# A change to a kernel

A Trainium2 kernel in Tile for eight cores. Each change is traced through the code before it is run; then its result is given, and at the end why.

## The inputs

From the reference program:

~~~python
kernel_name = 'mk_vit_tower_d1_tok_img768_r4_74b2d3'
~~~

The reference program's inputs, by name, type and shape, before any split over the cores:

~~~text
x: bfloat16 [128, 3, 128, 128]
L0_tok_conv_w: bfloat16 [196, 3, 3, 3]
L0_tok_conv_b: bfloat16 [196]
L0_tok_score_w: bfloat16 [3]
L0_tok_embed_w: bfloat16 [3, 192]
L0_tok_embed_b: bfloat16 [192]
L0_attn_Wq: bfloat16 [192, 256]
L0_attn_Wk: bfloat16 [192, 256]
L0_attn_Wv: bfloat16 [192, 256]
L0_attn_Wo: bfloat16 [256, 192]
L0_attn_Wg: bfloat16 [192, 192]
L0_ffn_router_w: bfloat16 [8, 192]
L0_ffn_router_b: bfloat16 [8]
L0_ffn_expert_w: bfloat16 [8, 192, 192]
L0_ffn_expert_b: bfloat16 [8, 192]
~~~

## The kernel

This version passes the check below.

~~~python
import ml_dtypes
import numpy as np
import concourse.bass as bass
import concourse.tile as tile
from concourse import mybir
F32 = mybir.dt.float32
BF = mybir.dt.bfloat16
F16 = mybir.dt.float16
ALU = mybir.AluOpType
AF = mybir.ActivationFunctionType
AX = mybir.AxisListType
PSUM = bass.MemoryType.PSUM
DRAM = bass.MemoryType.DRAM
NI = 16
S = 196
D = 192
HI = 34
LO = 6
TT = 98
W = 130
PL = W * W
NPX = 16384.0
CR = 1.5 * 2.0 ** 23
U16 = mybir.dt.uint16
QS = 2.0 ** 16
CB = 1.5 * 2.0 ** 24
CDD = 2.0 ** 24
I32 = mybir.dt.int32
GRP = 2
SMAX = 60.0
TG = 14
def input_shard_spec():
    return {"x": (("core_a", "core_b", "hbm"), None, None, None)}
def kernel(tc, ins, outs):
    nc = tc.nc
    out = outs[0]
    V, A, G, PE, SP = nc.vector, nc.scalar, nc.gpsimd, nc.tensor, nc.sync
    from contextlib import ExitStack
    with ExitStack() as es:
        cp = es.enter_context(tc.tile_pool(name="const", bufs=1))
        sp = es.enter_context(tc.tile_pool(name="work", bufs=2))
        ep_ = es.enter_context(tc.tile_pool(name="evp", bufs=1))
        hp = es.enter_context(tc.tile_pool(name="hpool", bufs=3))
        rlp = es.enter_context(tc.tile_pool(name="rlp", bufs=5))
        sm = es.enter_context(tc.tile_pool(name="small", bufs=3))
        pl = es.enter_context(tc.tile_pool(name="plog", bufs=3, space=PSUM))
        pld = es.enter_context(tc.tile_pool(name="plogd", bufs=2, space=PSUM))
        pa = es.enter_context(tc.tile_pool(name="pacc", bufs=1, space=PSUM))
        pm = es.enter_context(tc.tile_pool(name="pmisc", bufs=2, space=PSUM))
        dp = es.enter_context(tc.tile_pool(name="dram", bufs=1, space=DRAM))
        def psm(shape, dt=F32, name="pm"):
            return pm.tile(shape, dt, name=name, tag="pm")
        ctab = np.zeros((128, 998), np.float32)
        ctab[:, 802:998] = np.arange(S)[None, :]
        ctab[:, 0:128] = np.eye(128)
        ctab[0:98, 128:226] = (np.arange(98)[:, None] <= np.arange(98)[None, :])
        ctab[:, 226:260] = (HI - 1 - np.arange(HI))[None, :]
        ctab[:, 260:266] = (LO - 1 - np.arange(LO))[None, :]
        r_ = np.arange(128) % 32
        ctab[:, 566:572] = (r_[:, None] % LO == np.arange(LO)[None, :]) & (r_ < 5 * LO)[:, None]
        ctab[:, 268] = (r_ >= 3 * LO) & (r_ < 4 * LO)
        ctab[:, 269] = (r_ >= 4 * LO) & (r_ < 5 * LO)
        for v in range(3):
            ctab[:, 572 + v] = (r_ >= v * LO) & (r_ < (v + 1) * LO)
        p_ = np.arange(128) % 64
        ctab[:, 576:704] = 1.0
        ctab[:, 270] = (p_ < 63)
        ctab[:, 271] = (p_ == 63)
        one_row = (p_ == 63)[:, None]
        ctab[:, 272:370] = np.where(one_row, -CB, 0.0)
        ctab[:, 370:468] = np.where(one_row, (97 - np.arange(98) - 48)[None, :] / 128.0, 0.0)
        ctab[:, 468:566] = np.where(one_row, CB, 0.0)
        ctab[:, 704:802] = np.where(one_row, CDD, 0.0)
        seltab = np.zeros((8, 8 * 97), np.float32)
        for e in range(8):
            seltab[e, e * 97:(e + 1) * 97] = 1.0
        ct_d = nc.inline_tensor(ctab, name="ctab_k")
        sl_d = nc.inline_tensor(seltab, name="seltab_k")
        ct = cp.tile([128, 998], F32, name="ct")
        SP.dma_start(ct[:], ct_d[:, :])
        cw = cp.tile([98, 2, 28], BF, name="cw")
        A.dma_start(cw[:, :, 0:27], ins["L0_tok_conv_w"].rearrange("(j p) c a b -> p j (c a b)", p=98))
        A.dma_start(cw[:, :, 27:28], ins["L0_tok_conv_b"].rearrange("(j p o) -> p j o", p=98, o=1))
        scw = cp.tile([128, 3], BF, name="scw")
        A.dma_start(scw[:], ins["L0_tok_score_w"].rearrange("(o c) -> o c", o=1).to_broadcast([128, 3]))
        xall = cp.tile([128, NI, 3, W], BF, name="xall")
        NIM = 2
        im = [cp.tile([128, 64 * W], BF, name=f"im{k}") for k in range(NIM)]
        xp = [dp.tile([3, PL], BF, name=f"xp{k}") for k in range(NI)]
        zrow = cp.tile([3, 2, W], BF, name="zrow")
        V.memset(zrow[:], 0.0)
        V.memset(xall[:, :, :, 0:1], 0.0)
        V.memset(xall[:, :, :, 129:130], 0.0)
        on_d = nc.inline_tensor(np.ones((5, 64 * W), ml_dtypes.bfloat16), name="ones_k")
        for k in range(NIM):
            for g in range(4):
                A.dma_start(im[k][32 * g + 27:32 * g + 32, :], on_d[:, :])
        def load_x(i0, i1):
            for c in range(3):
                SP.dma_start(xall[:, i0:i1, c, 1:129], ins["x"][i0:i1, c].rearrange("i y x -> y i x"))
        load_x(0, 1)
        load_x(1, 4)
        load_x(4, NI)
        def load_image(i):
            load_im(xp[i], xall[:, i], im[i % NIM])
        def load_im(xpad, xsrc, t):
            p3 = xpad[:].rearrange("c (y x) -> c y x", x=W)
            SP.dma_start(p3[:, 0:130:129, :], zrow[:])
            SP.dma_start(p3[:, 1:129, :].rearrange("c y x -> y c x"), xsrc)
            for hh in range(2):
                for k in range(2):
                    for c in range(3):
                        src = bass.AP(xpad[:].tensor, xpad[:].offset + c * PL + 64 * hh * W, [[W, 3], [1, 3], [1, 64 * W - 2]])
                        q0 = 64 * hh + 32 * k + 9 * c
                        SP.dma_start(t[q0:q0 + 9, 0:64 * W - 2], src)
        load_image(0)
        slf = cp.tile([8, 776], F32, name="slf")
        SP.dma_start(slf[:], sl_d[:, :])
        ident = cp.tile([128, 128], BF, name="ident")
        V.tensor_copy(ident[:], ct[:, 0:128])
        nbias = cp.tile([128, 1], F32, name="nbias")
        V.memset(nbias[:], 1.0 - CDD)
        T34 = cp.tile([128, 2, 5, 98], BF, name="T34")
        V.tensor_copy(T34[:], ct[:, 272:468].rearrange("p (a c) -> p a c", a=2).unsqueeze(2).to_broadcast([128, 2, 5, 98]))
        W4 = cp.tile([128, S], F32, name="W4")
        V.tensor_copy(W4[:, 0:98], ct[:, 468:566])
        V.tensor_copy(W4[:, 98:196], ct[:, 704:802])
        cps = psm([128, S], name="cps")
        for g in range(4):
            for j in range(2):
                PE.matmul(cps[32 * g:32 * g + 28, j * 98:(j + 1) * 98], cw[:, j, :], ident[0:98, 0:98], start=True, stop=True)
        for g in range(4):
            r0 = slice(32 * g, 32 * g + 28)
            if g % 2 == 0:
                V.tensor_copy(W4[r0, 0:98], cps[r0, 98:196])
                V.tensor_copy(W4[r0, 98:196], cps[r0, 0:98])
            else:
                V.tensor_scalar(out=W4[r0, 98:196], in0=cps[r0, 98:196], scalar1=-1.0, scalar2=None, op0=ALU.mult)
        wsb = sm.tile([98, 2, 2], F32, name="wsb")
        for j in range(2):
            V.tensor_reduce(out=wsb[:, j, 0:1], in_=cw[:, j, 0:27], axis=AX.X, op=ALU.add, apply_absolute_value=True)
            V.tensor_reduce(out=wsb[:, j, 1:2], in_=cw[:, j, 27:28], axis=AX.X, op=ALU.add, apply_absolute_value=True)
        wmx = sm.tile([98, 2], F32, name="wmx")
        V.tensor_tensor(out=wmx[:], in0=wsb[:, 0, :], in1=wsb[:, 1, :], op=ALU.max)
        bw = cp.tile([128, 2], F32, name="bw")
        for k in range(2):
            bps = psm([128, 98], name="bps")
            PE.matmul(bps[:], wmx[:, k:k + 1].to_broadcast([98, 128]), ct[0:98, 0:98], start=True, stop=True)
            V.tensor_reduce(out=bw[:, k:k + 1], in_=bps[:], axis=AX.X, op=ALU.max)
        wtab = [cp.tile([128, S], BF, name=f"wtab{k}") for k in range(2)]
        qsc = cp.tile([128, NI], F32, name="qsc")
        xmx = cp.tile([128, NI], F32, name="xmx")
        def bounds(i0, i1, mx=None):
            n = i1 - i0
            if mx is None:
                mx = sm.tile([128, NI], F32, name="mx")
                V.tensor_reduce(out=mx[:, 0:n], in_=xall[:, i0:i1].rearrange("p i c x -> p i (c x)"), axis=AX.X, op=ALU.max, apply_absolute_value=True)
            mT = psm([NI, 128], name="mT")
            PE.transpose(mT[0:n, :], mx[:, 0:n], ct[:, 0:128])
            gx = sm.tile([NI, 1], F32, name="gx")
            V.tensor_reduce(out=gx[0:n], in_=mT[0:n, :], axis=AX.X, op=ALU.max)
            gd = sm.tile([NI, NI], F32, name="gd")
            V.tensor_scalar(out=gd[0:n, 0:n], in0=ct[0:n, 0:n], scalar1=gx[0:n], scalar2=None, op0=ALU.mult)
            gp = psm([128, NI], name="gpb")
            PE.matmul(gp[:, 0:n], ct[0:n, 576:704], gd[0:n, 0:n], start=True, stop=True)
            V.tensor_copy(xmx[:, i0:i1], gp[:, 0:n])
            q = qsc[:, i0:i1]
            V.tensor_scalar(out=q, in0=xmx[:, i0:i1], scalar1=bw[:, 0:1], scalar2=bw[:, 1:2], op0=ALU.mult, op1=ALU.add)
            V.tensor_scalar(out=q, in0=q, scalar1=1e-30, scalar2=1e30, op0=ALU.max, op1=ALU.min)
            V.tensor_scalar(out=q.bitcast(I32), in0=q.bitcast(I32), scalar1=0x7F800000, scalar2=None, op0=ALU.bitwise_and)
            V.reciprocal(q, q)
            V.tensor_scalar(out=q, in0=q, scalar1=QS, scalar2=None, op0=ALU.mult)
            V.tensor_scalar(out=q, in0=q, scalar1=ct[:, 270:271], scalar2=ct[:, 271:272], op0=ALU.mult, op1=ALU.add)
        def scale_tables(i):
            G.tensor_scalar(out=wtab[i % 2][:], in0=W4[:], scalar1=qsc[:, i:i + 1], scalar2=0.0, op0=ALU.mult, op1=ALU.add)
        bounds(0, 1)
        scale_tables(0)
        idh = cp.tile([128, 128], F16, name="idh")
        V.tensor_copy(idh[:], ct[:, 0:128])
        dscore = cp.tile([128, 3, 128], BF, name="dscore")
        for c in range(3):
            V.tensor_tensor(out=dscore[:, c, :], in0=ident[:], in1=scw[:, c:c + 1].to_broadcast([128, 128]), op=ALU.mult)
        cmask = cp.tile([98, 98], BF, name="cmask")
        V.tensor_copy(cmask[:], ct[0:98, 128:226])
        sel = cp.tile([8, 8, 97], BF, name="sel")
        V.tensor_copy(sel[:], slf[:].rearrange("p (e m) -> p e m", e=8))
        mhalf = cp.tile([128, 2], F32, name="mhalf")
        V.memset(mhalf[:], -0.5)
        wq = cp.tile([96, 2, 256], BF, name="wq")
        wk = cp.tile([96, 2, 256], BF, name="wk")
        wv = cp.tile([96, 2, 256], BF, name="wv")
        wg = cp.tile([96, 2, 192], BF, name="wg")
        wo = cp.tile([128, 2, 192], BF, name="wo")
        A.dma_start(wq[:], ins["L0_attn_Wq"].rearrange("(k p) m -> p k m", p=96))
        A.dma_start(wk[:], ins["L0_attn_Wk"].rearrange("(k p) m -> p k m", p=96))
        A.dma_start(wv[:], ins["L0_attn_Wv"].rearrange("(k p) m -> p k m", p=96))
        A.dma_start(wg[:], ins["L0_attn_Wg"].rearrange("(k p) m -> p k m", p=96))
        A.dma_start(wo[:], ins["L0_attn_Wo"].rearrange("(k p) m -> p k m", p=128))
        rwn = cp.tile([8, 192], BF, name="rwn")
        A.dma_start(rwn[:], ins["L0_ffn_router_w"][:, :])
        wen = cp.tile([96, 16, 192], BF, name="wen")
        A.dma_start(wen[:], ins["L0_ffn_expert_w"].rearrange("e (k p) h -> p (e k) h", p=96))
        hiC = cp.tile([128, HI, 64], BF, name="hiC")
        loC = cp.tile([128, 64, LO], BF, name="loC")
        vlb = [cp.tile([128, 64, 32], BF, name=f"vl{k}") for k in range(2)]
        wo2 = cp.tile([128, 2, 192], BF, name="wo2")
        ebB = cp.tile([98, 192], BF, name="ebB")
        A.dma_start(ebB[:], ins["L0_tok_embed_b"].rearrange("(o d) -> o d", o=1).to_broadcast([98, 192]))
        feb = cp.tile([128, 3, 192], BF, name="feb")
        A.dma_start(feb[:].rearrange("p a d -> p (a d)"), ins["L0_tok_embed_w"].rearrange("(o c) d -> o (c d)", o=1).to_broadcast([128, 576]))
        femb = cp.tile([128, 194], F32, name="femb")
        wr = cp.tile([97, 2, 8], BF, name="wr")
        A.dma_start(wr[96:97, 0, :], ins["L0_ffn_router_b"].rearrange("(o e) -> o e", o=1))
        we = cp.tile([97, 2, 8, 192], BF, name="we")
        A.dma_start(we[96:97, 0, :, :], ins["L0_ffn_expert_b"].rearrange("(o e) d -> o e d", o=1))
        NP2 = 2
        vx = [cp.tile([98, 2, 4, 65], F16, name=f"vx{k}") for k in range(NP2)]
        xT2 = [cp.tile([97, 2, S], F16, name=f"xT2{k}") for k in range(NP2)]
        nsh = cp.tile([128, NI, 128], BF, name="nsh")
        cz = cp.tile([98, NI, 2], F32, name="cz")
        fl = cp.tile([128, 1], I32, name="fl")
        def prep_bound():
            G.memset(nsh[:], 0.0)
            G.memset(cz[:], 1.0)
            mx = sm.tile([128, NI], F32, name="mx")
            for a in range(1, NI, 3):
                V.tensor_reduce(out=mx[:, a:a + 3], in_=xall[:, a:a + 3].rearrange("p i c x -> p i (c x)"), axis=AX.X, op=ALU.max, apply_absolute_value=True)
                yield
            yield
            bounds(1, NI, mx[:, 1:NI])
            sab = sm.tile([128, 1], F32, name="sab")
            V.tensor_reduce(out=sab[:], in_=scw[:], axis=AX.X, op=ALU.add, apply_absolute_value=True)
            fb = sm.tile([128, 1], F32, name="fb")
            V.tensor_reduce(out=fb[:], in_=xmx[:], axis=AX.X, op=ALU.max)
            V.tensor_tensor(out=fb[:], in0=fb[:], in1=sab[:], op=ALU.mult)
            V.tensor_scalar(out=fl[:], in0=fb[:], scalar1=SMAX, scalar2=None, op0=ALU.is_gt)
            yield
        def prep_rest():
            for k in range(2):
                G.memset(vlb[k][:], 0.0)
            G.tensor_copy(hiC[:], ct[:, 226:260].unsqueeze(2).to_broadcast([128, HI, 64]))
            G.tensor_copy(loC[:], ct[:, 260:266].unsqueeze(1).to_broadcast([128, 64, LO]))
            for k in range(NP2):
                G.memset(vx[k][:], 1.0)
                G.memset(xT2[k][:], 1.0)
            G.tensor_scalar(out=wo2[:], in0=wo[:], scalar1=0.5, scalar2=None, op0=ALU.mult)
            yield
            for e in range(8):
                eps_ = yield from pt([96, 2, 192], BF, name="eps")
                for kc in range(2):
                    for dc in range(2):
                        PE.transpose(eps_[:, kc, dc * 96:(dc + 1) * 96], wen[:, e * 2 + dc, kc * 96:(kc + 1) * 96], ident[0:96, 0:96])
                yield
                A.copy(we[0:96, :, e, :], eps_[:])
                rel()
                yield
            rps = yield from pt([96, 2, 8], BF, name="rps")
            for kc in range(2):
                PE.transpose(rps[:, kc, :], rwn[:, kc * 96:(kc + 1) * 96], ident[0:8, 0:8])
            yield
            A.copy(wr[0:96], rps[:])
            rel()
            yield
            V.tensor_scalar(out=femb[:, 0:192], in0=feb[:, 0, :], scalar1=ct[:, 572:573], scalar2=None, op0=ALU.mult)
            for v in range(1, 3):
                V.scalar_tensor_tensor(out=femb[:, 0:192], in0=feb[:, v, :], scalar=ct[:, 572 + v:573 + v], in1=femb[:, 0:192], op0=ALU.mult, op1=ALU.add)
            V.tensor_copy(femb[:, 192:194], ct[:, 268:270])
        def ln_stats(h, pfx):
            st = sm.tile([98, 2, 6], F32, name=pfx + "st")
            mv = sm.tile([98, 2, 2], F32, name=pfx + "mv")
            for t in range(2):
                V.bn_stats(st[:, t, :], h[:, t, :])
                V.bn_aggr(mv[:, t, :], st[:, t, :])
            rs = sm.tile([98, 2], F32, name=pfx + "rs")
            ve = sm.tile([98, 2], F32, name=pfx + "ve")
            V.tensor_scalar(out=ve[:], in0=mv[:, :, 1], scalar1=1e-5, scalar2=None, op0=ALU.add)
            G.tensor_tensor(out=rs[:], in0=ve[:], in1=mhalf[0:98, :], op=ALU.pow)
            return mv, rs
        def ln_nb(mv, rs, pfx):
            nb = sm.tile([98, 2], F32, name=pfx + "nb")
            V.scalar_tensor_tensor(out=nb[:], in0=mv[:, :, 0], scalar=-1.0, in1=rs[:], op0=ALU.mult, op1=ALU.mult)
            return nb
        def ln_apply(h, xn, rs, nb):
            for t in range(2):
                G.tensor_scalar(out=xn[:, t, :], in0=h[:, t, :], scalar1=rs[:, t:t + 1], scalar2=nb[:, t:t + 1], op0=ALU.mult, op1=ALU.add)
        live = [0]
        def pt(shape, dt=F32, name="pm"):
            while live[0] >= 2:
                yield
            live[0] += 1
            return psm(shape, dt, name)
        def rel():
            live[0] -= 1
        st_a, st_b, mines = {}, {}, {}
        def stage_a(i, bufs=None):
            imt, wt_i, mw = bufs or (im[i % NIM], wtab[i % 2], sp.tile([128, 128], F32, name="mw"))
            st_a[i] = mw
            for n in range(13):
                y0, nt = 5 * n, min(5, 64 - 5 * n)
                pd = [pld.tile([128, 5, 98], F32, name="ld") for _ in range(2)]
                pb = [pl.tile([128, 5, 98], F32, name="lb") for _ in range(2)]
                rws = [slice(64 * hh, 64 * hh + 64) for hh in range(2)]
                for q in range(nt):
                    for hh in range(2):
                        y = y0 + q
                        PE.matmul(pd[hh][:, q, :], imt[rws[hh], y * W:y * W + 128], wt_i[rws[hh], 98:196], start=True, stop=True)
                for q in range(nt):
                    for hh in range(2):
                        y = y0 + q
                        PE.matmul(pb[hh][:, q, :], imt[rws[hh], y * W:y * W + 128], wt_i[rws[hh], 0:98], start=(q == 0), stop=False)
                for a in range(2):
                    for hh in range(2):
                        y = y0 + nt - 1
                        PE.matmul(pb[hh][:, 0:nt, :], imt[rws[hh], y * W:y * W + 128], T34[rws[hh], a, 0:nt, :], start=False, stop=(a == 1))
                for hh in range(2):
                    rl = rlp.tile([128, 5, 98], F32, name="rl")
                    A.activation(out=rl[:, 0:nt, :], in_=pd[hh][:, 0:nt, :], func=AF.Relu, bias=nbias[:])
                    for q in range(nt):
                        jk = rlp.tile([128, 98], BF, name="jk")
                        ti = 2 * (y0 + q) + hh
                        V.tensor_tensor_reduce(out=jk[:], in0=pb[hh][:, q, :], in1=rl[:, q, :], scale=1.0, scalar=-3.0e38,
                                               op0=ALU.add, op1=ALU.max, accum_out=mw[:, ti:ti + 1])
                        if q == 2 and hh == 0 and n % 2 == 1:
                            yield
                    yield
        def stage_b(i, hf):
            xt = xall[:, i]
            mw = st_a[i]
            if hf == 0:
                rg = yield from pt([128, 4, 128], name="rg")
                for c in range(3):
                    PE.matmul(rg[:, c, :], xt[:, c, 1:129], ident[:], start=True, stop=True)
                for c in range(3):
                    PE.matmul(rg[:, 3, :], xt[:, c, 1:129], dscore[:, c, :], start=(c == 0), stop=False)
                PE.matmul(rg[:, 3, :], ident[:], nsh[:, i, :], start=False, stop=True)
                yield
                vv = sp.tile([128, 4, 64, 2], BF, name="vv")
                ef = sp.tile([128, 64, 2], F32, name="ef")
                A.activation(out=ef[:], in_=rg[:, 3, :].rearrange("p (g r) -> p r g", g=2), func=AF.Exp)
                yield
                rgs = sp.tile([128, 3, 64, 2], BF, name="rgs")
                A.copy(rgs[:], rg[:, 0:3, :].rearrange("p c (g r) -> p c r g", g=2))
                rel()
                yield
                G.tensor_tensor(out=vv[:, 0:3, :, :], in0=rgs[:], in1=ef[:].unsqueeze(1).to_broadcast([128, 3, 64, 2]), op=ALU.mult)
                G.tensor_scalar(out=vv[:, 3, :, :], in0=ef[:], scalar1=1.0, scalar2=0.0, op0=ALU.mult, op1=ALU.add)
                acc = pa.tile([128, 4 * HI], F32, name="acc")
                st_b[i] = (vv, acc)
                yield
            vv, acc = st_b[i]
            mh = mw[:, 64 * hf:64 * hf + 64]
            t1 = sm.tile([128, 64], F32, name="t1")
            G.tensor_scalar(out=t1[:], in0=mh, scalar1=1.0, scalar2=CR, op0=ALU.mult, op1=ALU.add)
            kk = sm.tile([128, 64], F32, name="kk")
            G.tensor_scalar(out=kk[:], in0=t1[:], scalar1=1.0, scalar2=-CR, op0=ALU.mult, op1=ALU.add)
            wd = sm.tile([128, 64], F32, name="wd")
            G.tensor_tensor(out=wd[:], in0=mh, in1=kk[:], op=ALU.subtract)
            par = sm.tile([128, 64], U16, name="par")
            V.tensor_scalar(out=par[:], in0=t1[:].bitcast(U16).rearrange("p (t k) -> p t k", k=2)[:, :, 0], scalar1=1, scalar2=None, op0=ALU.bitwise_and)
            G.tensor_scalar(out=kk[:], in0=wd[:], scalar1=128.0 / LO, scalar2=(48.0 - 0.5 * (LO - 1)) / LO, op0=ALU.mult, op1=ALU.add)
            hi17 = sm.tile([128, 64], F32, name="hi17")
            G.tensor_scalar(out=hi17[:], in0=kk[:], scalar1=CR, scalar2=CR, op0=ALU.add, op1=ALU.subtract)
            yield
            hb = sm.tile([128, 64], BF, name="hb")
            lb = sm.tile([128, 64], BF, name="lb")
            G.tensor_scalar(out=wd[:], in0=wd[:], scalar1=128.0, scalar2=48.0, op0=ALU.mult, op1=ALU.add)
            V.scalar_tensor_tensor(out=hb[:], in0=par[:], scalar=17.0, in1=hi17[:], op0=ALU.mult, op1=ALU.add)
            V.scalar_tensor_tensor(out=lb[:], in0=hi17[:], scalar=-float(LO), in1=wd[:], op0=ALU.mult, op1=ALU.add)
            yield
            ho = sp.tile([128, HI, 64], BF, name="ho")
            vl = vlb[hf][:, :, 0:30].rearrange("p t (v l) -> p v t l", l=LO)
            V.tensor_tensor(out=vl[:, 4, :, :], in0=lb[:].unsqueeze(2).to_broadcast([128, 64, LO]), in1=loC[:], op=ALU.is_equal)
            V.tensor_tensor(out=ho[:], in0=hb[:].unsqueeze(1).to_broadcast([128, HI, 64]), in1=hiC[:], op=ALU.is_equal)
            yield
            vvf = vv[:].rearrange("p c r g -> p c (r g)")[:, :, 64 * hf:64 * hf + 64]
            for v in range(4):
                G.tensor_tensor(out=vl[:, v, :, :], in0=vl[:, 4, :, :], in1=vvf[:, v, :].unsqueeze(2).to_broadcast([128, 64, LO]), op=ALU.mult)
                yield
            for _ in range(3):
                yield
            vlf = vlb[hf]
            for t4 in range(16):
                PE.matmul(acc[:], vlf[:, 4 * t4:4 * t4 + 4, :].rearrange("p t v -> p (t v)"), ho[:, :, 4 * t4:4 * t4 + 4].rearrange("p h t -> p t h"),
                          start=(hf == 0 and t4 == 0), stop=(hf == 1 and t4 == 15))
                if t4 % 2 == 1:
                    yield
        def stage_c(i):
            acc = st_b[i][1]
            accs = sp.tile([128, HI], F32, name="accs")
            for c in range(4):
                A.copy(accs[32 * c:32 * c + 32, :], acc[32 * c:32 * c + 32, HI * c:HI * c + HI])
            yield
            ax = sp.tile([128, HI, LO], F32, name="ax")
            V.tensor_tensor(out=ax[:], in0=accs[:].unsqueeze(2).to_broadcast([128, HI, LO]),
                            in1=ct[:, 566:572].unsqueeze(1).to_broadcast([128, HI, LO]), op=ALU.mult)
            axf = ax[:].rearrange("p h l -> p (h l)")
            yield
            yield
            F = yield from pt([98, 2, 194], name="F")
            for t in range(2):
                PE.matmul(F[:, t, :], axf[:, 4 + t * 102:4 + t * 102 + 98], femb[:], start=True, stop=True)
            yield
            yield
            dn = sm.tile([98, 2, 1], F32, name="dn")
            pr = sm.tile([98, 2, 1], F32, name="pr")
            V.tensor_scalar(out=dn[:], in0=F[:, :, 193:194], scalar1=-1.0, scalar2=NPX, op0=ALU.mult, op1=ALU.add)
            V.tensor_scalar(out=pr[:], in0=F[:, :, 193:194], scalar1=1.0, scalar2=None, op0=ALU.min)
            V.tensor_tensor(out=dn[:], in0=dn[:], in1=cz[:, i, :].unsqueeze(2), op=ALU.mult)
            V.tensor_tensor(out=dn[:], in0=dn[:], in1=F[:, :, 192:193], op=ALU.add)
            rd = sm.tile([98, 2, 1], F32, name="rd")
            V.reciprocal(rd[:], dn[:])
            yield
            h = hp.tile([98, 2, 192], F32, name="h")
            hp_ = sp.tile([98, 2, 192], F32, name="hp")
            for t in range(2):
                A.activation(out=hp_[:, t, :], in_=F[:, t, 0:192], func=AF.Copy, scale=rd[:, t, :])
            rel()
            yield
            for t in range(2):
                V.scalar_tensor_tensor(out=h[:, t, :], in0=ebB[:], scalar=pr[:, t, :], in1=hp_[:, t, :], op0=ALU.mult, op1=ALU.add)
            mv, rs = ln_stats(h, "a")
            yield
            yield
            yield
            nb = ln_nb(mv, rs, "a")
            yield
            xn = sp.tile([98, 2, 192], F16, name="xn")
            ln_apply(h, xn, rs, nb)
            yield
            yield
            yield
            yield
            xTp = yield from pt([96, 2, S], F16, name="xTp")
            for t in range(2):
                for kc in range(2):
                    PE.transpose(xTp[:, kc, t * 98:(t + 1) * 98], xn[:, t, kc * 96:(kc + 1) * 96], idh[0:98, 0:98])
            yield
            xT = sp.tile([96, 2, S], F16, name="xT")
            A.copy(xT[:], xTp[:])
            rel()
            yield
            yield
            qk = []
            for nm, wt in (("q", wq), ("k", wk)):
                qp = yield from pt([128, 2, S], name=nm + "p")
                for m in range(2):
                    for kc in range(2):
                        PE.matmul(qp[:, m, :], wt[:, kc, m * 128:(m + 1) * 128], xT[:, kc, :], start=(kc == 0), stop=(kc == 1))
                yield
                u = sp.tile([128, 2, S], F32, name=nm + "u")
                A.activation(out=u[:], in_=qp[:], func=AF.Relu, scale=-1.0)
                A.activation(out=u[:], in_=u[:], func=AF.Exp, scale=-1.0)
                yield
                qt = sp.tile([128, 2, S], BF, name=nm + "t")
                V.scalar_tensor_tensor(out=qt[:], in0=qp[:], scalar=0.0, in1=u[:], op0=ALU.max, op1=ALU.add)
                rel()
                yield
                qk.append(qt)
            qT, kT = qk
            vxi = vx[i % NP2]
            vp = yield from pt([98, 2, 256], name="vp")
            for t in range(2):
                for kc in range(2):
                    PE.matmul(vp[:, t, :], xT[:, kc, t * 98:(t + 1) * 98], wv[:, kc, :], start=(kc == 0), stop=(kc == 1))
            yield
            A.copy(vxi[:, :, :, 0:64], vp[:].rearrange("p t (h d) -> p t h d", h=4))
            rel()
            yield
            gp_ = yield from pt([98, 2, 192], name="gp")
            for t in range(2):
                for kc in range(2):
                    PE.matmul(gp_[:, t, :], xT[:, kc, t * 98:(t + 1) * 98], wg[:, kc, :], start=(kc == 0), stop=(kc == 1))
            yield
            tg = hp.tile([98, 2, 192], F16, name="tg")
            A.activation(out=tg[:], in_=gp_[:], func=AF.Tanh, scale=0.5)
            rel()
            yield
            am = sp.tile([98, 4, 3, 98], BF, name="am")
            for hh in range(4):
                ap_ = yield from pt([98, 3, 98], name="ap")
                pr0 = 64 * (hh % 2)
                m = hh // 2
                PE.matmul(ap_[:, 0:2, :].rearrange("p a b -> p (a b)"), kT[pr0:pr0 + 64, m, 0:98], qT[pr0:pr0 + 64, m, :], start=True, stop=True)
                PE.matmul(ap_[:, 2, :], kT[pr0:pr0 + 64, m, 98:196], qT[pr0:pr0 + 64, m, 98:196], start=True, stop=True)
                yield
                A.copy(am[:, hh, :, :], ap_[:])
                rel()
                yield
            yield
            for blk in (0, 2):
                G.tensor_tensor(out=am[:, :, blk, :], in0=am[:, :, blk, :], in1=cmask[:].unsqueeze(1).to_broadcast([98, 4, 98]), op=ALU.mult)
                yield
            yield
            yield
            o = sp.tile([98, 2, 4, 64], F16, name="o")
            for t in range(2):
                nm = yield from pt([98, 4, 65], name="nm")
                for hh in range(4):
                    if t == 0:
                        PE.matmul(nm[:, hh, :], am[:, hh, 0, :], vxi[:, 0, hh, :], start=True, stop=True)
                    else:
                        PE.matmul(nm[:, hh, :], am[:, hh, 1, :], vxi[:, 0, hh, :], start=True, stop=False)
                        PE.matmul(nm[:, hh, :], am[:, hh, 2, :], vxi[:, 1, hh, :], start=False, stop=True)
                yield
                rr = sm.tile([98, 4, 1], F32, name="rr")
                V.tensor_scalar(out=rr[:], in0=nm[:, :, 64:65], scalar1=1e-6, scalar2=None, op0=ALU.max)
                V.reciprocal(rr[:], rr[:])
                yield
                for hh in range(4):
                    A.activation(out=o[:, t, hh, :], in_=nm[:, hh, 0:64], func=AF.Copy, scale=rr[:, hh, :])
                rel()
                yield
            yield
            oTp = yield from pt([128, 2, S], F16, name="oTp")
            of = o[:].rearrange("p t h d -> p t (h d)")
            for t in range(2):
                for m in range(2):
                    PE.transpose(oTp[:, m, t * 98:(t + 1) * 98], of[:, t, m * 128:(m + 1) * 128], idh[0:98, 0:98])
            yield
            oT = sp.tile([128, 2, S], F16, name="oT")
            A.copy(oT[:], oTp[:])
            rel()
            yield
            yield
            ao = yield from pt([98, 2, 192], name="ao")
            for t in range(2):
                for m in range(2):
                    PE.matmul(ao[:, t, :], oT[:, m, t * 98:(t + 1) * 98], wo2[:, m, :], start=(m == 0), stop=(m == 1))
            yield
            ga = sp.tile([98, 2, 192], F32, name="ga")
            V.scalar_tensor_tensor(out=ga[:], in0=tg[:], scalar=1.0, in1=ao[:], op0=ALU.add, op1=ALU.mult)
            rel()
            yield
            h2 = hp.tile([98, 2, 192], F32, name="h2")
            G.tensor_tensor(out=h2[:], in0=h[:], in1=ga[:], op=ALU.add)
            yield
            yield
            yield
            mv, rs = ln_stats(h2, "b")
            yield
            yield
            yield
            nb = ln_nb(mv, rs, "b")
            yield
            xm = sp.tile([98, 2, 192], F16, name="xm")
            ln_apply(h2, xm, rs, nb)
            yield
            yield
            yield
            yield
            xTp2 = yield from pt([96, 2, S], F16, name="xTp2")
            for t in range(2):
                for kc in range(2):
                    PE.transpose(xTp2[:, kc, t * 98:(t + 1) * 98], xm[:, t, kc * 96:(kc + 1) * 96], idh[0:98, 0:98])
            yield
            x2 = xT2[i % NP2]
            A.copy(x2[0:96], xTp2[:])
            rel()
            yield
            yield
            rp = yield from pt([98, 2, 8], name="rp")
            for t in range(2):
                PE.matmul(rp[:, t, :], x2[0:97, 0, t * 98:(t + 1) * 98], wr[0:97, 0, :], start=True, stop=False)
                PE.matmul(rp[:, t, :], x2[0:96, 1, t * 98:(t + 1) * 98], wr[0:96, 1, :], start=False, stop=True)
            yield
            t8 = sm.tile([98, 2, 8], F32, name="t8")
            for t in range(2):
                V.max(t8[:, t, :], rp[:, t, :])
            ex = sm.tile([98, 2, 8], F32, name="ex")
            V.tensor_tensor(out=ex[:], in0=rp[:], in1=t8[:, :, 0:1].to_broadcast([98, 2, 8]), op=ALU.subtract)
            mk = sm.tile([98, 2, 8], F32, name="mk")
            V.tensor_tensor(out=mk[:], in0=rp[:], in1=t8[:, :, 1:2].to_broadcast([98, 2, 8]), op=ALU.is_ge)
            rel()
            yield
            A.activation(out=ex[:], in_=ex[:], func=AF.Exp)
            yield
            V.tensor_tensor(out=mk[:], in0=mk[:], in1=ex[:], op=ALU.mult)
            zz = sm.tile([98, 2], F32, name="zz")
            V.tensor_reduce(out=zz[:], in_=ex[:], axis=AX.X, op=ALU.add)
            sz = sm.tile([98, 2], F32, name="sz")
            V.tensor_reduce(out=sz[:], in_=mk[:], axis=AX.X, op=ALU.add)
            V.scalar_tensor_tensor(out=sz[:], in0=zz[:], scalar=1e-9, in1=sz[:], op0=ALU.mult, op1=ALU.add)
            V.reciprocal(sz[:], sz[:])
            wt_ = sm.tile([98, 2, 8], F16, name="wt")
            V.tensor_tensor(out=wt_[:], in0=mk[:], in1=sz[:].unsqueeze(2).to_broadcast([98, 2, 8]), op=ALU.mult)
            yield
            yield
            wTp = yield from pt([8, S], F16, name="wTp")
            for t in range(2):
                PE.transpose(wTp[:, t * 98:(t + 1) * 98], wt_[:, t, :], idh[0:98, 0:98])
            yield
            wT = sp.tile([8, S], F16, name="wT")
            A.copy(wT[:], wTp[:])
            rel()
            yield
            yield
            xs = sp.tile([97, 2, 8, S], F16, name="xs")
            for ep in range(4):
                wBp = yield from pt([97, 2, S], name="wBp")
                for e2 in range(2):
                    PE.matmul(wBp[:, e2, :], sel[:, 2 * ep + e2, :], wT[:], start=True, stop=True)
                yield
                wB = sp.tile([97, 2, S], F16, name="wB")
                A.copy(wB[:], wBp[:])
                rel()
                yield
                for kc in range(2):
                    E_ = V if kc == 1 and ep % 2 == 0 else G
                    E_.tensor_tensor(out=xs[:, kc, 2 * ep:2 * ep + 2, :], in0=x2[:, kc:kc + 1, :].to_broadcast([97, 2, S]), in1=wB[:], op=ALU.mult)
            yield
            yield
            mo = yield from pt([98, 2, 192], name="mo")
            for t in range(2):
                for e in range(8):
                    PE.matmul(mo[:, t, :], xs[0:97, 0, e, t * 98:(t + 1) * 98], we[0:97, 0, e, :], start=(e == 0), stop=False)
                    PE.matmul(mo[:, t, :], xs[0:96, 1, e, t * 98:(t + 1) * 98], we[0:96, 1, e, :], start=False, stop=(e == 7))
                    if e % 4 == 3:
                        yield
            if i % GRP == 0:
                mines[0] = sp.tile([98, GRP, 2, 192], BF, name="mine")
            mine = mines[0]
            mos = sp.tile([98, 2, 192], F32, name="mos")
            A.copy(mos[:], mo[:])
            rel()
            yield
            G.tensor_tensor(out=mine[:, i % GRP, :, :], in0=mos[:], in1=h2[:], op=ALU.add)
            yield
            yield
            if i % GRP == GRP - 1:
                evt = ep_.tile([128, 8, GRP * 384], BF, name="ev")
                ev = evt[0:98]
                with tc.collective(replica_groups=[list(range(8))], shared_outs=[ev], sems=1) as cc:
                    (recv,) = cc.sems
                    mf = mine[:].rearrange("p a t d -> p (a t d)")
                    inc = cc.remote_dma_broadcast_einops(ev, mf, remote_sem=recv, repeat="R p f -> S p R f")
                    cc.wait_inc(recv, inc, acquire=[ev])
                i0 = i - GRP + 1
                for a in range(GRP):
                    dst = out.rearrange("(r j) (t p) d -> j p r t d", r=8, p=98)[i0 + a]
                    srcv = ev.rearrange("p r (a t d) -> a p r t d", a=GRP, t=2)[a]
                    for t in range(2):
                        SP.dma_start(dst[:, :, t], srcv[:, :, t])
        def row_maxima():
            xq = dp.tile([3, PL], BF, name="xq")
            mem = ep_.tile([128, 8, GRP * 384], BF, name="ev")
            memf = mem[:].rearrange("p a b -> p (a b)")
            used = [0]
            def carve(n, dt=BF):
                k = n * (2 if dt == F32 else 1)
                v = memf[:, used[0]:used[0] + k]
                used[0] += k
                return v.bitcast(dt) if dt != BF else v
            xc = carve(3 * W).rearrange("p (c x) -> p c x", x=W)
            t1 = carve(128, F32)
            sv = carve(128, F32)
            par = carve(128, U16)
            sc = carve(128).rearrange("p (r g) -> p r g", g=2)
            svi = carve(128)
            mx = carve(S, F32)
            mB = carve(S)
            dg = carve(98, F32)[0:98]
            tot = carve(128, F32)
            part = carve(128, F32)
            mwq = carve(128, F32)
            with tc.For_i(0, NI, 1) as iv:
                xi = xall[:, bass.ds(iv, 1)].rearrange("p o c x -> p (o c) x")
                V.tensor_copy(xc, xi)
                load_im(xq, xc, im[1])
                qc = sm.tile([128, 1], F32, name="qc")
                V.tensor_copy(qc[:], qsc[:, bass.ds(iv, 1)])
                G.tensor_scalar(out=wtab[1][:], in0=W4[:], scalar1=qc[:], scalar2=0.0, op0=ALU.mult, op1=ALU.add)
                for _ in stage_a(-1, (im[1], wtab[1], mwq)):
                    pass
                mw = st_a[-1]
                V.tensor_scalar(out=t1, in0=mw[:], scalar1=1.0, scalar2=CR, op0=ALU.mult, op1=ALU.add)
                V.tensor_scalar(out=sv, in0=t1, scalar1=1.0, scalar2=-CR, op0=ALU.mult, op1=ALU.add)
                V.tensor_tensor(out=sv, in0=mw[:], in1=sv, op=ALU.subtract)
                V.tensor_scalar(out=par, in0=t1.bitcast(U16).rearrange("p (t k) -> p t k", k=2)[:, :, 0], scalar1=1, scalar2=None, op0=ALU.bitwise_and)
                V.tensor_scalar(out=sv, in0=sv, scalar1=-128.0, scalar2=147.0, op0=ALU.mult, op1=ALU.add)
                V.scalar_tensor_tensor(out=sv, in0=par, scalar=-98.0, in1=sv, op0=ALU.mult, op1=ALU.add)
                sp_ = psm([128, 128], name="msc")
                for c in range(3):
                    PE.matmul(sp_[:], xc[:, c, 1:129], dscore[:, c, :], start=(c == 0), stop=(c == 2))
                V.tensor_copy(sc, sp_[:].rearrange("p (g r) -> p r g", g=2))
                scf = sc.rearrange("p r g -> p (r g)")
                V.tensor_copy(svi, sv)
                for g in range(S // TG):
                    oh = sp.tile([128, TG, 128], BF, name="ho")
                    V.tensor_tensor(out=oh[:], in0=svi.unsqueeze(1).to_broadcast([128, TG, 128]),
                                    in1=ct[:, 802 + g * TG:802 + (g + 1) * TG].unsqueeze(2).to_broadcast([128, TG, 128]), op=ALU.is_equal)
                    V.tensor_tensor(out=oh[:], in0=oh[:], in1=scf.unsqueeze(1).to_broadcast([128, TG, 128]), op=ALU.mult)
                    V.tensor_reduce(out=mx[:, g * TG:(g + 1) * TG], in_=oh[:], axis=AX.X, op=ALU.max)
                mm = sm.tile([98, 2], F32, name="mm")
                for t in range(2):
                    mT = psm([98, 128], name="mmT")
                    PE.transpose(mT[:], mx[:, t * 98:(t + 1) * 98], ct[:, 0:128])
                    V.tensor_reduce(out=mm[:, t:t + 1], in_=mT[:], axis=AX.X, op=ALU.max)
                    V.tensor_scalar(out=dg, in0=ct[0:98, 0:98], scalar1=mm[:, t:t + 1], scalar2=None, op0=ALU.mult)
                    mb = psm([128, 98], name="mmb")
                    PE.matmul(mb[:], ct[0:98, 576:704], dg, start=True, stop=True)
                    V.tensor_copy(mB[:, t * 98:(t + 1) * 98], mb[:])
                V.tensor_scalar(out=mm[:], in0=mm[:], scalar1=0.0, scalar2=None, op0=ALU.max)
                ce = sm.tile([98, 2], F32, name="ce")
                A.activation(out=ce[:], in_=mm[:], func=AF.Exp, scale=-1.0)
                V.tensor_copy(cz[:, bass.ds(iv, 1), :].rearrange("p o t -> p (o t)"), ce[:])
                V.memset(tot, 0.0)
                for g in range(S // TG):
                    oh = sp.tile([128, TG, 128], BF, name="ho")
                    V.tensor_tensor(out=oh[:], in0=svi.unsqueeze(1).to_broadcast([128, TG, 128]),
                                    in1=ct[:, 802 + g * TG:802 + (g + 1) * TG].unsqueeze(2).to_broadcast([128, TG, 128]), op=ALU.is_equal)
                    V.tensor_tensor(out=oh[:], in0=oh[:], in1=mB[:, g * TG:(g + 1) * TG].unsqueeze(2).to_broadcast([128, TG, 128]), op=ALU.mult)
                    V.tensor_reduce(out=part, in_=oh[:].rearrange("p s t -> p t s"), axis=AX.X, op=ALU.add)
                    V.tensor_tensor(out=tot, in0=tot, in1=part, op=ALU.add)
                V.tensor_scalar(out=nsh[:, bass.ds(iv, 1), :].rearrange("p o (g r) -> p (o r) g", g=2), in0=tot.rearrange("p (r g) -> p r g", g=2),
                                scalar1=-1.0, scalar2=None, op0=ALU.mult)
        from itertools import chain
        active = []
        def step():
            for o_ in list(active):
                if next(o_, "end") == "end":
                    active.remove(o_)
        with tc.manual_schedule(engines={mybir.EngineType.PE, mybir.EngineType.Activation, mybir.EngineType.DVE, mybir.EngineType.Pool}):
            for i in range(NI):
                if i == 0:
                    active.append(prep_bound())
                elif i + 1 < NI:
                    load_image(i + 1)
                for r_, _ in enumerate(stage_a(i)):
                    if r_ == 9 and i == 0:
                        flag = nc.values_load(fl[0:1, 0:1], min_val=0, max_val=1)
                        with tc.If(flag):
                            row_maxima()
                        load_image(1)
                        active.append(prep_rest())
                    if r_ == 6 + 9 * (i == 0) and i + 1 < NI:
                        scale_tables(i + 1)
                    if r_ == 17:
                        active.append(stage_b(i, 0))
                    if r_ == 2 and i > 0:
                        active.append(chain(stage_b(i - 1, 1), stage_c(i - 1)))
                    step()
            active.append(chain(stage_b(NI - 1, 1), stage_c(NI - 1)))
            while active:
                step()
~~~

## The check

Each version is built for the chip and then run in the instruction-level simulator with its race detector on. The run must end, and the outputs must be finite and agree with the reference within bounds. A version can fail by a data race, a semaphore race, a deadlock, NaN or inf, wrong values, a read of memory that it has not written, or a refusal by the build. The simulator fills memory that was never written with NaN and refuses most reads of bytes that still belong to an earlier tile. Tile gives a tile its slot at its first write; tiles of one tag take their slots in the order in which the code first writes them, while other ready work may be reordered; a deadlock over slots is found when the kernel is built.

## Change 1, to the kernel above

~~~diff
--- before.py
+++ after.py
@@ -1,4 +1,3 @@
-import ml_dtypes
 import numpy as np
 import concourse.bass as bass
 import concourse.tile as tile
@@ -91,29 +90,31 @@
         V.memset(zrow[:], 0.0)
         V.memset(xall[:, :, :, 0:1], 0.0)
         V.memset(xall[:, :, :, 129:130], 0.0)
-        on_d = nc.inline_tensor(np.ones((5, 64 * W), ml_dtypes.bfloat16), name="ones_k")
-        for k in range(NIM):
-            for g in range(4):
-                A.dma_start(im[k][32 * g + 27:32 * g + 32, :], on_d[:, :])
+        G.memset(im[0][:, 0:32 * W], 1.0)
+        V.memset(im[0][:, 32 * W:64 * W], 1.0)
+        G.memset(im[1][:], 1.0)
         def load_x(i0, i1):
             for c in range(3):
                 SP.dma_start(xall[:, i0:i1, c, 1:129], ins["x"][i0:i1, c].rearrange("i y x -> y i x"))
         load_x(0, 1)
-        load_x(1, 4)
-        load_x(4, NI)
         def load_image(i):
             load_im(xp[i], xall[:, i], im[i % NIM])
-        def load_im(xpad, xsrc, t):
+        def load_im(xpad, xsrc, t, parts=1):
             p3 = xpad[:].rearrange("c (y x) -> c y x", x=W)
             SP.dma_start(p3[:, 0:130:129, :], zrow[:])
             SP.dma_start(p3[:, 1:129, :].rearrange("c y x -> y c x"), xsrc)
-            for hh in range(2):
-                for k in range(2):
-                    for c in range(3):
-                        src = bass.AP(xpad[:].tensor, xpad[:].offset + c * PL + 64 * hh * W, [[W, 3], [1, 3], [1, 64 * W - 2]])
-                        q0 = 64 * hh + 32 * k + 9 * c
-                        SP.dma_start(t[q0:q0 + 9, 0:64 * W - 2], src)
-        load_image(0)
+            n = 64 // parts
+            for pc in range(parts):
+                ln = n * W - (2 if pc == parts - 1 else 0)
+                for hh in range(2):
+                    for k in range(2):
+                        for c in range(3):
+                            src = bass.AP(xpad[:].tensor, xpad[:].offset + c * PL + (64 * hh + n * pc) * W, [[W, 3], [1, 3], [1, ln]])
+                            q0 = 64 * hh + 32 * k + 9 * c
+                            SP.dma_start(t[q0:q0 + 9, n * pc * W:n * pc * W + ln], src)
+        load_im(xp[0], xall[:, 0], im[0], 4)
+        load_x(1, 4)
+        load_x(4, NI)
         slf = cp.tile([8, 776], F32, name="slf")
         SP.dma_start(slf[:], sl_d[:, :])
         ident = cp.tile([128, 128], BF, name="ident")
@@ -191,28 +192,28 @@
         wv = cp.tile([96, 2, 256], BF, name="wv")
         wg = cp.tile([96, 2, 192], BF, name="wg")
         wo = cp.tile([128, 2, 192], BF, name="wo")
-        A.dma_start(wq[:], ins["L0_attn_Wq"].rearrange("(k p) m -> p k m", p=96))
-        A.dma_start(wk[:], ins["L0_attn_Wk"].rearrange("(k p) m -> p k m", p=96))
-        A.dma_start(wv[:], ins["L0_attn_Wv"].rearrange("(k p) m -> p k m", p=96))
-        A.dma_start(wg[:], ins["L0_attn_Wg"].rearrange("(k p) m -> p k m", p=96))
-        A.dma_start(wo[:], ins["L0_attn_Wo"].rearrange("(k p) m -> p k m", p=128))
+        SP.dma_start(wq[:], ins["L0_attn_Wq"].rearrange("(k p) m -> p k m", p=96))
+        SP.dma_start(wk[:], ins["L0_attn_Wk"].rearrange("(k p) m -> p k m", p=96))
+        SP.dma_start(wv[:], ins["L0_attn_Wv"].rearrange("(k p) m -> p k m", p=96))
+        SP.dma_start(wg[:], ins["L0_attn_Wg"].rearrange("(k p) m -> p k m", p=96))
+        SP.dma_start(wo[:], ins["L0_attn_Wo"].rearrange("(k p) m -> p k m", p=128))
         rwn = cp.tile([8, 192], BF, name="rwn")
-        A.dma_start(rwn[:], ins["L0_ffn_router_w"][:, :])
+        SP.dma_start(rwn[:], ins["L0_ffn_router_w"][:, :])
         wen = cp.tile([96, 16, 192], BF, name="wen")
-        A.dma_start(wen[:], ins["L0_ffn_expert_w"].rearrange("e (k p) h -> p (e k) h", p=96))
+        SP.dma_start(wen[:], ins["L0_ffn_expert_w"].rearrange("e (k p) h -> p (e k) h", p=96))
         hiC = cp.tile([128, HI, 64], BF, name="hiC")
         loC = cp.tile([128, 64, LO], BF, name="loC")
         vlb = [cp.tile([128, 64, 32], BF, name=f"vl{k}") for k in range(2)]
         wo2 = cp.tile([128, 2, 192], BF, name="wo2")
         ebB = cp.tile([98, 192], BF, name="ebB")
-        A.dma_start(ebB[:], ins["L0_tok_embed_b"].rearrange("(o d) -> o d", o=1).to_broadcast([98, 192]))
+        SP.dma_start(ebB[:], ins["L0_tok_embed_b"].rearrange("(o d) -> o d", o=1).to_broadcast([98, 192]))
         feb = cp.tile([128, 3, 192], BF, name="feb")
-        A.dma_start(feb[:].rearrange("p a d -> p (a d)"), ins["L0_tok_embed_w"].rearrange("(o c) d -> o (c d)", o=1).to_broadcast([128, 576]))
+        SP.dma_start(feb[:].rearrange("p a d -> p (a d)"), ins["L0_tok_embed_w"].rearrange("(o c) d -> o (c d)", o=1).to_broadcast([128, 576]))
         femb = cp.tile([128, 194], F32, name="femb")
         wr = cp.tile([97, 2, 8], BF, name="wr")
-        A.dma_start(wr[96:97, 0, :], ins["L0_ffn_router_b"].rearrange("(o e) -> o e", o=1))
+        SP.dma_start(wr[96:97, 0, :], ins["L0_ffn_router_b"].rearrange("(o e) -> o e", o=1))
         we = cp.tile([97, 2, 8, 192], BF, name="we")
-        A.dma_start(we[96:97, 0, :, :], ins["L0_ffn_expert_b"].rearrange("(o e) d -> o e d", o=1))
+        SP.dma_start(we[96:97, 0, :, :], ins["L0_ffn_expert_b"].rearrange("(o e) d -> o e d", o=1))
         NP2 = 2
         vx = [cp.tile([98, 2, 4, 65], F16, name=f"vx{k}") for k in range(NP2)]
         xT2 = [cp.tile([97, 2, S], F16, name=f"xT2{k}") for k in range(NP2)]
@@ -721,18 +722,18 @@
                     active.remove(o_)
         with tc.manual_schedule(engines={mybir.EngineType.PE, mybir.EngineType.Activation, mybir.EngineType.DVE, mybir.EngineType.Pool}):
             for i in range(NI):
-                if i == 0:
-                    active.append(prep_bound())
-                elif i + 1 < NI:
+                if 0 < i and i + 1 < NI:
                     load_image(i + 1)
                 for r_, _ in enumerate(stage_a(i)):
-                    if r_ == 9 and i == 0:
+                    if r_ == 6 and i == 0:
+                        active.append(prep_bound())
+                    if r_ == 14 and i == 0:
                         flag = nc.values_load(fl[0:1, 0:1], min_val=0, max_val=1)
                         with tc.If(flag):
                             row_maxima()
                         load_image(1)
                         active.append(prep_rest())
-                    if r_ == 6 + 9 * (i == 0) and i + 1 < NI:
+                    if r_ == 6 + 10 * (i == 0) and i + 1 < NI:
                         scale_tables(i + 1)
                     if r_ == 17:
                         active.append(stage_b(i, 0))
~~~

### Trace

1. The diff, in order.
 - The `ml_dtypes` import is dropped.
 - The `ones_k` table and its eight DMAs into rows 27..31 of each 32 become whole-tile memsets of `im[0]` (two halves, G and V) and `im[1]` (G).
 - `load_x(1, 4)` and `load_x(4, NI)` move behind the first image load.
 - `load_im` gains `parts`; the first call uses 4.
 - Eleven weight and bias loads move from the A queue to SP.
 - In the main loop, `prep_bound` starts at r_ 6 instead of 0, the flag block runs at 14 instead of 9, and `scale_tables(1)` at 16 instead of 15.

2. Import. The only use of `ml_dtypes` was in `on_d`, which goes too. The other tables (`ctab`, `seltab`) use `np.float32`. No name is left dangling.

3. Memsets. Does every im byte that stage_a reads still have its writer? Rows 32g+27..32g+31 now get 1.0 over all 8320 columns. Those are the bytes the old DMA wrote. Data rows 32g..32g+26 get 1.0 first and are then overwritten by `SP.dma_start(t[q0:q0 + 9, ...])` with q0 = 64hh+32k+9c, which covers 0..26, 32..58, 64..90 and 96..122. The memsets precede the DMAs in program order and overlap them, so the WAW dependency is tracked. G writes SBUF from partition 0, and V does the same; both are legal. The halves split at column 32*W = 4160, so they are disjoint. `im[1]` is memset before both `row_maxima` and `load_image(1)` write it.

4. `load_im` with parts=4: n=16. For pc=0, ln=2080, the destination is columns 0..2079 and the source starts at 64*hh*W. For pc=2 the destination is 4160..6239 and the source starts at (64hh+32)*W. For pc=3, ln=2078, the destination is 6240..8317. The destination column minus the source offset is the same in each piece as in the single-piece form, so the image is identical. Source bound at hh=1, pc=3: 112W + 2W + 2 + 2077 = 16899 = 130W-1, the last element of the plane. At pc=2, hh=1 the last element is 96W+2W+2+2079 = 114W+1, also inside. Stage_a reads up to 63*130+127 = 8317, which is the last column written.

5. With parts=1, n=64, ln = 64W-2 and the source starts at 64*hh*W, which is the old form. The positional call `load_im(xq, xc, im[1])` still fits.

6. `load_x` order. Image 0 is loaded before `load_im(xp[0], xall[:, 0], ...)` reads it. Images 1..15 are loaded before the main loop in program order, so `prep_bound` reads `xall[:, 1:16]` with writers behind it. The border columns were memset earlier.

7. Weight loads on SP. Both queues are hardware DGE by the Trainium skill's DMA page, and none of these transfers casts where the A form did not. Do the consumers still come later? `wo` is read by `wo2` in `prep_rest`. `wen` and `rwn` feed transposes there, and `feb` feeds `femb`. All are after the loads, under unchanged names. `wr[96:97]` and `we[96:97]` stay disjoint from `A.copy(wr[0:96]...)` and `A.copy(we[0:96]...)`. None of these DMAs waits on anything later, so SP adds no cycle.

8. Yield numbering of stage_a. Even n gives 2 yields and odd n gives 3: n=0 → r 0,1; n=1 → 2,3,4; n=2 → 5,6; n=3 → 7,8,9; n=4 → 10,11; n=5 → 12,13,14; n=6 → 15,16. The last, n=12, ends at r=31.

9. Is `fl` written before `values_load` at r_ 14? `prep_bound` is appended at r=6 and stepped in that same trip. Reductions a=1,4,7,10,13 occur at r=6,7,8,9,10. At r=11 it reaches the bare `yield`. At r=12 it runs `bounds(1, NI, ...)` and writes `fl`; at r=13 it ends. The flag is read at r=14, two trips later, so no read of unwritten `fl` follows.

10. Does the If sit where stage_a holds PSUM slots? `row_maxima` first-writes `ld` (2 bufs) and `lb` (3 bufs) tiles. If a tile of the outer stage_a still had readers after the If, the block would wait for a release behind it and deadlock. r=14 is the final yield of n=5, with hh=1 done: both `pd` and both `pb` of n=5 have had their last reads. The n=6 tiles are not yet written. The old r=9 was likewise the end of n=3. The suspicion ends at the position of that `yield`.

11. The `pm` tag inside the If: `prep_bound` finished at r=13, and its `mT` and `gpb` tiles are read within `bounds`. `prep_rest` is appended only after the If, and `stage_b` at 17, so `live` is 0. The `ev` tile has no earlier user.

12. `scale_tables(1)` at r=16 reads `qsc[:, 1:2]`, written at r=12. It also comes after `row_maxima` used `wtab[1]` at 14, so the loop's last contents (image 15) are overwritten. `load_image(1)` likewise follows the If and restores `im[1]`. stage_a(1) starts after r=31.

13. `nsh` and `cz` are memset at r=6 (first step of `prep_bound`), ahead of the If that may fill them and of `stage_b(0, 0)` at r=17, which reads `nsh[:, 0, :]`.

14. `prep_rest` starts at r=14 in place of 9. Step 1 (r=14) fills `vlb`, `hiC`, `loC`, `vx`, `xT2`, `wo2`. `stage_b(0,0)` starts at 17 and touches `vlb[0]`, `hiC` and `loC` later. Then come 16 yields for experts and 2 for the router; `femb` is written on step 20, which is i=1, r=1. `stage_c(0)` begins only after `stage_b(0,1)`, started at i=1 r=2 with about 18 yields, so near r=20. Is there a pt delay? `prep_rest` and `stage_b` hold at most one each, and a third `pt` user cannot be active before stage_c, so `live` never blocks `prep_rest`. `femb`, `wr` and `we` are in place.

15. The main-loop condition `0 < i and i + 1 < NI` gives load_image(2) at i=1 up to load_image(15) at i=14, as before. Image 1 comes from the r=14 block.

16. Weighing. No fault was met. The riskiest new placement is the If at r_ 14 in the middle of stage_a; it closes because r=14 is n=5's last yield and because `fl` is written at r=12. The remaining doubt is in how the builder treats the moved DMAs and memsets around the conditional loop. The forecast is that the version passes.

Verdict before the run: it passes the check (chance of passing: 93 in 100).

### Result

The version passed the check.

## Why change 1 passed

A near version deadlocked:

~~~text
concourse.bass_interp.DeadlockException: Deadlock detected!
Tile ld_706 (needed by I-673, BassTileConditionalBlock from kernel.py::732) is waiting for a slot of tag 'ld' (without tag= or offset=, a tile's tag is its name) of pool 'plogd' (bufs=2); only 1 of that tag's slots is held (by ld_620), but this control-flow block can't start until as many are free as its body uses.
If the tiles on a line above must be live at the same time, raise bufs= for their tag or give some of them another tag.
Core 0, ins I-1535, InstDMACopy from kernel.py::114 deadlocked waiting for instruction I-1350, InstMatmult from kernel.py::315 to complete in instruction I-1535
[cut]
~~~

From that version to this one:

~~~diff
--- before.py
+++ after.py
@@ -726,7 +726,7 @@
                     load_image(i + 1)
                 for r_, _ in enumerate(stage_a(i)):
-                    if r_ == 5 and i == 0:
+                    if r_ == 6 and i == 0:
                         active.append(prep_bound())
-                    if r_ == 13 and i == 0:
+                    if r_ == 14 and i == 0:
                         flag = nc.values_load(fl[0:1, 0:1], min_val=0, max_val=1)
                         with tc.If(flag):
@@ -734,5 +734,5 @@
                         load_image(1)
                         active.append(prep_rest())
-                    if r_ == 6 + 9 * (i == 0) and i + 1 < NI:
+                    if r_ == 6 + 10 * (i == 0) and i + 1 < NI:
                         scale_tables(i + 1)
                     if r_ == 17:
~~~

The change could most easily have broken at the trip where `tc.If(flag)` cuts into `stage_a(0)`. The rule, stated by the near version's message, is that a control-flow block cannot start until as many slots of a tag are free as its body uses. `row_maxima` runs a whole `stage_a`, so its body uses both `ld` slots (`bufs=2`).

Yields per n are 2 for even n and 3 for odd n, so n=5 owns r_ 12, 13 and 14. At r_ 13 only hh=0 is finished. `pd[1]` still awaits its `A.activation(... in_=pd[hh] ...)`, which is issued after the block. That is likely the held `ld_620`. The block waits for a slot whose reader comes behind it, and Tile finds the deadlock while building.

`if r_ == 14 and i == 0:` puts the block after n=5's hh=1 reads and before n=6's first write, so no `ld` or `lb` tile is live across it. The passing kernel before the change was protected the same way: its r_ 9 is the last yield of n=3.

Starting `prep_bound` at r_ 6 still writes `fl` at r_ 12, ahead of `values_load`. In the near version, started at r_ 5, it wrote `fl` at r_ 11, so the flag was not the trouble.

The trace in hindsight. The forecast was right. Step 10 decided it: it asked whether an outer tile "still had readers after the If" and closed this at n=5's last yield, the same boundary the near version missed by one trip. Recounted: 32 yields, n=5 on r_ 12 to 14, `fl` at r_ 12, `femb` at i=1 r_ 1, `stage_c(0)` from r_ 20, last source element 16899, last column 8317, eleven moved loads. All agree. The result settles the doubt in step 16 about "moved DMAs and memsets around the conditional loop" for the build, and for the simulator only on the path that these inputs take. What the chip does was not run.

To carry over. When a conditional block is moved inside an interleaved generator, recount the yields and check that no tile whose tag the block's body needs in full still has a reader behind the block.
